# A change to a kernel

A Trainium2 kernel in Tile. Each change is traced through the code before it is run; then its result is given, and at the end why.

## The inputs

The reference program's inputs, by name, type and shape:

~~~text
L0_attn_x: float32 [32, 512, 256]
L0_attn_Wq: float32 [256, 256]
L0_attn_bq: float32 [256]
L0_attn_Wk: float32 [256, 256]
L0_attn_bk: float32 [256]
L0_attn_Wv: float32 [256, 256]
L0_attn_bv: float32 [256]
L0_attn_Wp: float32 [256, 256]
L0_attn_bp: float32 [256]
L0_attn_Wo: float32 [256, 256]
L0_attn_bo: float32 [256]
L0_attn_u: float32 [1, 16, 1, 16]
L0_attn_v: float32 [1, 16, 1, 16]
L0_ffn_gate_w: float32 [256, 8]
L0_ffn_w1: float32 [8, 256, 1024]
L0_ffn_w2: float32 [8, 1024, 256]
~~~

## The kernel

This version passes the check below.

~~~python
from collections import deque
from contextlib import ExitStack
import numpy as np
import concourse.bass as bass
from concourse import mybir
from concourse._compat import with_exitstack
from concourse.masks import make_identity
F32 = mybir.dt.float32
F32R = mybir.dt.float32r
BF16 = mybir.dt.bfloat16
U32 = mybir.dt.uint32
AF = mybir.ActivationFunctionType
ALU = mybir.AluOpType
AX = mybir.AxisListType
PSUM = bass.MemoryType.PSUM
DRAM = bass.MemoryType.DRAM
P = 128
EPS = 1e-5
BQ, BK, U, V, BP = range(5)
Q_SLOTS = (0, 0, 0, 1, 1, 2)
K_SLOTS = (0, 1, 2, 0, 1, 0)
SLOTS = 6
GELU_A = 0.7978845608028654
GELU_B = 0.044715
@with_exitstack
def attn_moe_kernel(
    ctx: ExitStack,
    tc,
    x: bass.AP,
    wq: bass.AP,
    wk: bass.AP,
    wv: bass.AP,
    wp: bass.AP,
    wo: bass.AP,
    bv: bass.AP,
    bo: bass.AP,
    cols: bass.AP,
    hmask: bass.AP,
    sinu: bass.AP,
    gate_w: bass.AP,
    w1: bass.AP,
    w2: bass.AP,
    out: bass.AP,
):
    nc = tc.nc
    B, S, D = x.shape
    E, _, FF = w1.shape
    H, HD = 16, 16
    NB = S // P
    DC = D // P
    FC = FF // P
    CAP = 2 * S // E
    RW = D + E
    VW = HD + 1
    assert (S, D, E, CAP, FC) == (512, 256, 8, P, 8) and B % 16 == 0
    const = ctx.enter_context(tc.tile_pool(name="const", bufs=1))
    dram = ctx.enter_context(tc.tile_pool(name="dram", bufs=1, space=DRAM))
    ident = const.tile([P, P], F32, name="ident")
    make_identity(nc, ident)
    cl = const.tile([P, 5, 2], F32, name="cl")
    nc.sync.dma_start(cl, cols)
    bvb = const.tile([P, D], F32, name="bvb")
    nc.sync.dma_start(bvb, bv.partition_broadcast(P))
    bob = const.tile([P, 1, D], F32, name="bob")
    nc.sync.dma_start(bob[:, 0, :], bo.partition_broadcast(P))
    qb = const.tile([P, DC], F32, name="qb")
    nc.vector.tensor_tensor(qb, cl[:, BQ, :], cl[:, U, :], ALU.add)
    nc.vector.tensor_scalar(qb, qb, 0.25, None, ALU.mult)
    idx = [const.tile([P, P], U32, name=f"idx_{k}") for k in range(B // 16)]
    rows = [dram.tile([S, RW], F32, name=f"rows_{b}", tag=f"rows_{b}") for b in range(B)]
    moe = [dram.tile([S, D], F32, name=f"moe_{b}", tag=f"moe_{b}") for b in range(B)]
    park = [dram.tile([S, D], F32, name=f"park_{b}", tag=f"park_{b}") for b in range(B)]
    wts = {
        n: [const.tile([P, DC, D], F32R, name=f"{n}_{h}") for h in ("hi", "lo")]
        for n in ("wq", "wk", "wv", "wo")
    }
    pst = const.tile([SLOTS * HD + 3, H, S], BF16, name="pst")
    qst = [const.tile([SLOTS * HD + 3, 4, S], BF16, name=f"qst_{i}") for i in range(3)]
    kst = [const.tile([SLOTS * HD, 4, S], BF16, name=f"kst_{i}") for i in range(3)]
    for t in qst:
        nc.vector.memset(t[SLOTS * HD :], 1.0)
    vts = [const.tile([P, NB, H * VW + 15], F32, name=f"vt_{i}") for i in range(2)]
    for t in vts:
        nc.gpsimd.memset(t, 1.0)
    with ExitStack() as ph:
        sp = ph.enter_context(tc.tile_pool(name="set", bufs=2))
        s1 = ph.enter_context(tc.tile_pool(name="set1", bufs=1))
        ps = ph.enter_context(tc.tile_pool(name="ps_set", bufs=2, space=PSUM))
        def headwise(t):
            return t.rearrange("p k (h c x) -> p k c h x", h=8, c=2)
        for name, src in (("wq", wq), ("wk", wk), ("wv", wv), ("wo", wo)):
            raw = sp.tile([P, DC, D], F32, tag="wraw", name=f"{name}_raw")
            nc.sync.dma_start(raw, src.rearrange("(c p) d -> p c d", p=P))
            if name in ("wq", "wk"):
                srt = sp.tile([P, DC, 2, 8, HD], F32, tag="wsrt", name=f"{name}_srt")
                for k in range(DC):
                    nc.vector.tensor_scalar(
                        srt[:, k], headwise(raw)[:, k], 0.25 if name == "wq" else 1.0, None,
                        ALU.mult,
                    )
                raw = srt.rearrange("p k c h x -> p k (c h x)")
            hi, lo = wts[name]
            nc.vector.tensor_copy(hi, raw)
            nc.vector.tensor_tensor(lo, raw, hi.bitcast(F32), ALU.subtract)
        raw = sp.tile([P, DC, D], F32, tag="wraw", name="wp_raw")
        nc.sync.dma_start(raw, wp.rearrange("(c p) d -> p c d", p=P))
        wps = sp.tile([P, DC, 2, 8, HD], F32, tag="wsrt", name="wp_srt")
        for k in range(DC):
            nc.vector.tensor_copy(wps[:, k], headwise(raw)[:, k])
        sn = s1.tile([P, DC, S], F32, name="sn")
        nc.sync.dma_start(sn, sinu.rearrange("(c p) s -> p c s", p=P))
        hm = s1.tile([P, DC, H], F32, name="hm")
        nc.sync.dma_start(hm, hmask)
        vmu = s1.tile([P, DC], F32, name="vmu")
        nc.vector.tensor_tensor(vmu, cl[:, V, :], cl[:, U, :], ALU.subtract)
        def thirds(src, n, name):
            parts = []
            for i in range(3):
                t = s1.tile([n, S], BF16, name=f"{name}_{i}")
                nc.vector.tensor_copy(t, src)
                if i < 2:
                    nc.vector.tensor_tensor(src, src, t, ALU.subtract)
                parts.append(t)
            return parts
        posT = []
        for c in range(DC):
            pp = ps.tile([P, S], F32, tag="pp", name=f"pp_{c}")
            for dc in range(DC):
                nc.tensor.matmul(
                    pp, wps[:, dc, c].rearrange("p h x -> p (h x)"), sn[:, dc, :],
                    start=(dc == 0), stop=(dc == DC - 1),
                )
            t = s1.tile([P, S], F32, name=f"posT_{c}")
            nc.vector.tensor_scalar(t, pp, cl[:, BP, c : c + 1], None, ALU.add)
            posT.append(t)
            nc.vector.tensor_scalar(hm[:, c, :], hm[:, c, :], vmu[:, c : c + 1], None, ALU.mult)
        pc = ps.tile([P, S], F32, tag="pp", name="pcr")
        for c in range(DC):
            nc.tensor.matmul(pc[:H], hm[:, c, :], posT[c], start=(c == 0), stop=(c == DC - 1))
        cr = s1.tile([H, S], F32, name="cr")
        nc.vector.tensor_copy(cr, pc[:H])
        crd = dram.tile([3, H, S], BF16, name="crd")
        for i, t in enumerate(thirds(cr, H, "crp")):
            nc.sync.dma_start(crd[i], t)
        nc.sync.dma_start(pst[SLOTS * HD :], crd)
        pv = pst.rearrange("p (h c) s -> p c h s", c=2)
        for c in range(DC):
            pd = dram.tile([3, P, S], BF16, name=f"posd_{c}")
            for i, t in enumerate(thirds(posT[c], P, f"posp_{c}")):
                nc.sync.dma_start(pd[i], t)
            for sl in range(SLOTS):
                nc.sync.dma_start(
                    pv[sl * HD : (sl + 1) * HD, c], pd[K_SLOTS[sl]].rearrange("(h p) s -> p h s", p=HD)
                )
    m1 = ctx.enter_context(tc.tile_pool(name="m1", bufs=1))
    m2 = ctx.enter_context(tc.tile_pool(name="m2", bufs=2))
    m3 = ctx.enter_context(tc.tile_pool(name="m3", bufs=3))
    psc = ctx.enter_context(tc.tile_pool(name="sc", bufs=4))
    pet = ctx.enter_context(tc.tile_pool(name="et", bufs=5))
    dsc = ctx.enter_context(tc.tile_pool(name="dsc", bufs=3, space=DRAM))
    ps_s = ctx.enter_context(tc.tile_pool(name="ps_s", bufs=3, space=PSUM))
    ps_t = ctx.enter_context(tc.tile_pool(name="ps_t", bufs=2, space=PSUM))
    ps_h = ctx.enter_context(tc.tile_pool(name="ps_h", bufs=2, space=PSUM))
    ps_a = ctx.enter_context(tc.tile_pool(name="ps_a", bufs=1, space=PSUM))
    G = 2
    def routing():
        with ExitStack() as ph:
            r1 = ph.enter_context(tc.tile_pool(name="rt1", bufs=1))
            r2 = ph.enter_context(tc.tile_pool(name="rt2", bufs=2))
            gw = r1.tile([P, DC, E], F32, name="gw")
            nc.sync.dma_start(gw, gate_w.rearrange("(c p) e -> p c e", p=P))
            neghalf = r1.tile([P, G * NB], F32, name="neghalf")
            nc.gpsimd.memset(neghalf, -0.5)
            zero = r1.tile([P, NB, D], F32, name="zero")
            nc.gpsimd.memset(zero, 0.0)
            keys = r1.tile([P, S], F32, name="keys")
            nc.gpsimd.iota(
                keys, [[-1, S]], base=S, channel_multiplier=0, allow_small_or_imprecise_dtypes=True
            )
            prs = [r1.tile([P, NB, 16, E], F32, name=f"pr_{k}") for k in range(B // 16)]
            def route(g):
                xg = r2.tile([P, G, NB, RW], F32, tag="xg", name=f"xg_{g}")
                for b in range(G):
                    nc.sync.dma_start(
                        xg[:, b, :, :D], x[g * G + b].rearrange("(t p) d -> p t d", p=P)
                    )
                    nc.gpsimd.dma_start(moe[g * G + b].rearrange("(t p) d -> p t d", p=P), zero)
                st = r2.tile([P, G * NB, 6], F32, tag="st", name=f"st_{g}")
                mv = r2.tile([P, G * NB, 2], F32, tag="mv", name=f"mv_{g}")
                for i in range(G * NB):
                    nc.vector.bn_stats(st[:, i, :], xg[:, i // NB, i % NB, :D])
                    nc.vector.bn_aggr(mv[:, i, :], st[:, i, :])
                    if i % 4 == 3:
                        yield 1600
                var = r2.tile([P, G * NB], F32, tag="var", name=f"var_{g}")
                nc.vector.tensor_scalar(var, mv[:, :, 1], EPS, None, ALU.add)
                rstd = r2.tile([P, G * NB], F32, tag="rstd", name=f"rstd_{g}")
                nc.gpsimd.tensor_tensor(rstd, var, neghalf, ALU.pow)
                yield 400
                logits = ps_a.tile([P, NB, G, E], F32, tag="acc", name=f"lg_{g}")
                for b in range(G):
                    for h in range(2):
                        for t in range(2 * h, 2 * h + 2):
                            i = b * NB + t
                            nc.vector.tensor_scalar(
                                xg[:, b, t, :D], xg[:, b, t, :D], mv[:, i, 0:1],
                                rstd[:, i : i + 1], ALU.subtract, ALU.mult,
                            )
                        pt = ps_h.tile([P, DC, 256], F32, tag="h", name=f"rxT_{g}_{b}_{h}")
                        for dc in range(DC):
                            for t in range(2):
                                nc.tensor.transpose(
                                    pt[:, dc, t * P : (t + 1) * P],
                                    xg[:, b, 2 * h + t, dc * P : (dc + 1) * P], ident,
                                )
                        xnT = r2.tile([P, DC, 256], F32, tag="xnT", name=f"rxnT_{g}_{b}_{h}")
                        nc.scalar.copy(xnT, pt)
                        for t in range(2):
                            for dc in range(DC):
                                nc.tensor.matmul(
                                    logits[:, 2 * h + t, b, :], xnT[:, dc, t * P : (t + 1) * P],
                                    gw[:, dc, :], start=(dc == 0), stop=(dc == DC - 1),
                                )
                        yield 1400
                pr = r2.tile([P, NB * G, E], F32, tag="pr", name=f"prg_{g}")
                lf = logits.rearrange("p t b e -> p (t b) e")
                red = r2.tile([P, NB * G, 1], F32, tag="red", name=f"red_{g}")
                nc.vector.tensor_reduce(red, lf, AX.X, ALU.max)
                nc.vector.tensor_tensor(pr, lf, red.to_broadcast([P, NB * G, E]), ALU.subtract)
                nc.scalar.activation(pr, pr, AF.Exp)
                tot = r2.tile([P, NB * G, 1], F32, tag="tot", name=f"tot_{g}")
                nc.vector.tensor_reduce(tot, pr, AX.X, ALU.add)
                nc.vector.reciprocal(tot, tot)
                k, g0 = divmod(g * G, 16)
                prk = prs[k][:, :, g0 : g0 + G, :]
                nc.vector.tensor_tensor(
                    prk, pr.rearrange("p (t b) e -> p t b e", t=NB),
                    tot.rearrange("p (t b) o -> p t b o", t=NB).to_broadcast([P, NB, G, E]),
                    ALU.mult,
                )
                for b in range(G):
                    nc.vector.tensor_scalar(xg[:, b, :, D:], prk[:, :, b, :], 0.5, None, ALU.mult)
                    nc.sync.dma_start(
                        rows[g * G + b].rearrange("(t p) d -> p t d", p=P), xg[:, b]
                    )
                yield 1600
            def choose(k):
                plane = ps_h.tile([P, NB, P], F32, tag="h", name=f"plane_{k}")
                for t in range(NB):
                    nc.tensor.transpose(
                        plane[:, t, :], prs[k][:, t].rearrange("p b e -> p (b e)"), ident
                    )
                left = r2.tile([P, S], F32, tag="left", name=f"left_{k}")
                nc.vector.tensor_copy(left, plane.rearrange("p t q -> p (t q)"))
                yield 800
                for r in range(CAP // 8):
                    m8 = r2.tile([P, 8], F32, tag="m8", name=f"m8_{k}_{r}")
                    nc.vector.max(m8, left)
                    rest = r2.tile([P, S], F32, tag="left", name=f"left_{k}_{r}")
                    nc.vector.match_replace(rest, m8, left, -1.0)
                    left = rest
                    yield 1200
                key = r2.tile([P, S], F32, tag="left", name=f"key_{k}")
                nc.vector.scalar_tensor_tensor(key, left, 0.0, keys, ALU.is_lt, ALU.mult)
                top = r1.tile([P, P], F32, tag="top", name=f"top_{k}")
                for r in range(CAP // 8):
                    m8 = top[:, r * 8 : r * 8 + 8]
                    nc.vector.max(m8, key)
                    if r + 1 < CAP // 8:
                        rest = r2.tile([P, S], F32, tag="left", name=f"key_{k}_{r}")
                        nc.vector.match_replace(rest, m8, key, -1.0)
                        key = rest
                    yield 1200
                nc.vector.tensor_scalar(top, top, -1.0, float(S), ALU.mult, ALU.add)
                pt = ps_h.tile([P, P], F32, tag="h", name=f"ptop_{k}")
                nc.tensor.transpose(pt, top, ident)
                nc.vector.tensor_copy(idx[k], pt)
                yield 400
            for g in range(B // G):
                yield from route(g)
                if g == 0:
                    yield None
                if (g + 1) * G % 16 == 0:
                    yield from choose(g * G // 16)
    def halves(src, name, pool=None):
        pool = pool or m1
        hi = pool.tile([P, 2, 256], F32R, tag="hi", name=f"{name}_hi")
        nc.scalar.copy(hi, src)
        lo = pool.tile([P, 2, 256], F32R, tag="lo", name=f"{name}_lo")
        nc.vector.tensor_tensor(lo, src, hi.bitcast(F32), ALU.subtract)
        return hi, lo
    def product(dst, pairs, first=True, last=True):
        n = len(pairs)
        for i, ((lh, ll), (rh, rl)) in enumerate(pairs):
            nc.tensor.matmul(dst, lh, rh, start=first and i == 0, stop=False)
            nc.tensor.matmul(dst, lh, rl, start=False, stop=False)
            nc.tensor.matmul(dst, ll, rh, start=False, stop=last and i == n - 1)
    PASS = 330
    parts = {}
    def project(b):
        qp = m1.tile([P, 3, 2, S], BF16, tag="qp", name=f"qp_{b}")
        kp = m1.tile([P, 3, 2, S], BF16, tag="kp", name=f"kp_{b}")
        vt = vts[b % 2]
        parts[b] = (qp, kp)
        src = rows[b].rearrange("(t p) d -> p t d", p=P)
        for h in range(2):
            xr = m3.tile([P, 2, RW], F32, tag="xr", name=f"pxr_{b}_{h}")
            nc.gpsimd.dma_start(xr, src[:, 2 * h : 2 * h + 2])
            yield 0
            px = ps_h.tile([P, 2, 256], F32, tag="h", name=f"pxT_{b}_{h}")
            for dc in range(DC):
                for t in range(2):
                    nc.tensor.transpose(
                        px[:, dc, t * P : (t + 1) * P], xr[:, t, dc * P : (dc + 1) * P], ident
                    )
            xh, xl = halves(px, f"px_{b}_{h}")
            yield 440
            cs = slice(h * 256, h * 256 + 256)
            for name, dst, bias in (("wq", qp, qb), ("wk", kp, cl[:, BK, :])):
                wh, wl = wts[name]
                pq = ps_h.tile([P, 2, 256], F32, tag="h", name=f"p{name}_{b}_{h}")
                for c in range(2):
                    fs = slice(c * P, (c + 1) * P)
                    product(
                        pq[:, c, :],
                        [((wh[:, dc, fs], wl[:, dc, fs]), (xh[:, dc, :], xl[:, dc, :]))
                         for dc in range(DC)],
                    )
                r = m1.tile([P, 2, 256], F32, tag="res", name=f"r{name}_{b}_{h}")
                for c in range(2):
                    nc.scalar.activation(
                        dst[:, 0, c, cs], pq[:, c, :], AF.Identity, bias=bias[:, c : c + 1]
                    )
                    nc.vector.scalar_tensor_tensor(
                        r[:, c, :], pq[:, c, :], bias[:, c : c + 1], dst[:, 0, c, cs],
                        ALU.add, ALU.subtract,
                    )
                nc.scalar.copy(dst[:, 1, :, cs], r)
                nc.vector.tensor_tensor(dst[:, 2, :, cs], r, dst[:, 1, :, cs], ALU.subtract)
                yield 4 * PASS
            wh, wl = wts["wv"]
            pv = ps_h.tile([P, 2, 256], F32, tag="h", name=f"pv_{b}_{h}")
            for t in range(2):
                ts = slice(t * P, (t + 1) * P)
                product(
                    pv[:, t, :],
                    [((xh[:, dc, ts], xl[:, dc, ts]), (wh[:, dc, :], wl[:, dc, :]))
                     for dc in range(DC)],
                )
            for t in range(2):
                nc.vector.tensor_tensor(
                    vt[:, 2 * h + t, : H * VW].rearrange("p (h d) -> p h d", d=VW)[:, :, :HD],
                    pv[:, t, :].rearrange("p (h d) -> p h d", d=HD),
                    bvb.rearrange("p (h d) -> p h d", d=HD), ALU.add,
                )
            yield 4 * PASS
    def stack(u):
        b, w = divmod(u, 4)
        for dst, src, slots in ((qst[u % 3], parts[b][0], Q_SLOTS), (kst[u % 3], parts[b][1], K_SLOTS)):
            dv = dst.rearrange("p (i c) s -> p i c s", c=2)
            for i in range(2):
                r0 = (2 * w + i) * HD
                for sl in range(SLOTS):
                    nc.sync.dma_start(
                        dv[sl * HD : (sl + 1) * HD, i], src[r0 : r0 + HD, slots[sl]]
                    )
    attn = {}
    parked, summed = set(), set()
    def merge(u, pav):
        b, w = divmod(u, 4)
        if w == 0:
            attn[b] = m1.tile([P, NB, D], F32, tag="attn", name=f"attn_{b}")
        pt = ps_h.tile([P, NB, 4, 32], F32, tag="h", name=f"pavT_{u}")
        for t in range(NB):
            nc.tensor.transpose(
                pt[:, t].rearrange("p j d -> p (j d)"), pav[:, t * P : (t + 1) * P], ident
            )
        rs = m2.tile([P, NB, 4, 1], F32, tag="rs", name=f"rs_{u}")
        nc.vector.reciprocal(rs, pt[:, :, :, HD : HD + 1])
        nc.vector.tensor_tensor(
            attn[b][:, :, 64 * w : 64 * w + 64].rearrange("p t (j d) -> p t j d", d=HD),
            pt[:, :, :, :HD], rs.to_broadcast([P, NB, 4, HD]), ALU.mult,
        )
        yield 440
        if w == 3:
            yield from finish(b)
    def finish(b):
        at = attn.pop(b)
        wh, wl = wts["wo"]
        for h in range(2):
            sl = slice(2 * h * P, (2 * h + 2) * P)
            xb = m2.tile([P, 2, D], F32, tag="xb", name=f"xb_{b}_{h}")
            nc.gpsimd.dma_start(xb, x[b, sl].rearrange("(t p) d -> p t d", p=P))
            nc.gpsimd.tensor_tensor(xb, xb, bob.to_broadcast([P, 2, D]), ALU.add)
            pa = ps_h.tile([P, 2, 256], F32, tag="h", name=f"paT_{b}_{h}")
            for c in range(2):
                for t in range(2):
                    nc.tensor.transpose(
                        pa[:, c, t * P : (t + 1) * P], at[:, 2 * h + t, c * P : (c + 1) * P], ident
                    )
            ah, al = halves(pa, f"pa_{b}_{h}")
            yield 440
            po = ps_h.tile([P, 2, 256], F32, tag="h", name=f"po_{b}_{h}")
            for t in range(2):
                ts = slice(t * P, (t + 1) * P)
                product(
                    po[:, t, :],
                    [((ah[:, c, ts], al[:, c, ts]), (wh[:, c, :], wl[:, c, :])) for c in range(2)],
                )
            nc.vector.tensor_tensor(xb, po, xb, ALU.add)
            nc.gpsimd.dma_start(park[b][sl].rearrange("(t p) d -> p t d", p=P), xb)
            yield 4 * PASS
        parked.add(b)
        if b in summed:
            yield from final(b)
    def final(b):
        for h in range(2):
            sl = slice(2 * h * P, (2 * h + 2) * P)
            mo = spare().tile([P, 2, D], F32, tag="wraw", name=f"mo_{b}_{h}")
            nc.gpsimd.dma_start(mo, moe[b][sl].rearrange("(t p) d -> p t d", p=P))
            xb = m2.tile([P, 2, D], F32, tag="xb", name=f"xf_{b}_{h}")
            nc.gpsimd.dma_start(xb, park[b][sl].rearrange("(t p) d -> p t d", p=P))
            mb = m2.tile([P, 2, D], BF16, tag="y", name=f"mb_{b}_{h}")
            nc.vector.tensor_copy(mb, mo)
            nc.vector.tensor_tensor(xb, xb, mb, ALU.add)
            nc.sync.dma_start(out[b, sl].rearrange("(t p) d -> p t d", p=P), xb)
            yield 0
    lent = []
    def spare():
        return lent[0]
    def experts():
        w1p = ctx.enter_context(tc.tile_pool(name="w1p", bufs=1))
        lent.append(w1p)
        g3 = ctx.enter_context(tc.tile_pool(name="g3", bufs=3))
        pwt = ctx.enter_context(tc.tile_pool(name="wt", bufs=FC))
        jobs = [(e, p) for e in range(E) for p in range(B // 2)]
        wtile = {}
        def load(e, f):
            raw = w1p.tile([P, 2, 256], F32, tag="wraw", name=f"wraw_{e}_{f}")
            nc.gpsimd.dma_start(
                raw[:, 0, :].rearrange("p (c q) -> p c q", c=DC),
                w1[e].rearrange("(c p) f -> p c f", p=P)[:, :, f * P : (f + 1) * P],
            )
            nc.gpsimd.dma_start(raw[:, 1, :], w2[e, f * P : (f + 1) * P, :])
            hi = pwt.tile([P, 2, 256], F32R, tag="whi", name=f"whi_{e}_{f}")
            lo = pwt.tile([P, 2, 256], F32R, tag="wlo", name=f"wlo_{e}_{f}")
            nc.scalar.copy(hi, raw)
            nc.vector.tensor_tensor(lo, raw, hi.bitcast(F32), ALU.subtract)
            wtile[e, f] = (hi, lo)
        def gather(e, p):
            xr = m3.tile([P, 2, RW], F32, tag="xr", name=f"xg_{e}_{p}")
            for i in range(2):
                b = 2 * p + i
                r = b % 16 * E + e
                nc.gpsimd.indirect_dma_start(
                    out=xr[:, i, :], out_offset=None, in_=rows[b][:, :],
                    in_offset=bass.IndirectOffsetOnAxis(ap=idx[b // 16][:, r : r + 1], axis=0),
                )
            return xr
        def transposed(e, p, xr):
            px = ps_h.tile([P, 2, 256], F32, tag="h", name=f"xT_{e}_{p}")
            for dc in range(DC):
                for i in range(2):
                    nc.tensor.transpose(
                        px[:, dc, i * P : (i + 1) * P], xr[:, i, dc * P : (dc + 1) * P], ident
                    )
            return halves(px, f"x_{e}_{p}", m2)
        def hidden(e, p, fp, xh, xl):
            ph = ps_h.tile([P, 2, 256], F32, tag="h", name=f"h_{e}_{p}_{fp}")
            for k in range(2):
                wh, wl = wtile[e, 2 * fp + k]
                product(
                    ph[:, k, :],
                    [((wh[:, 0, dc * P : (dc + 1) * P], wl[:, 0, dc * P : (dc + 1) * P]),
                      (xh[:, dc, :], xl[:, dc, :])) for dc in range(DC)],
                )
            s = m2.tile([P, 2, 256], F32, tag="gs", name=f"gs_{e}_{p}_{fp}")
            nc.scalar.activation(s, ph, AF.Square)
            nc.vector.scalar_tensor_tensor(s, s, 1.0 / GELU_B, ph, ALU.add, ALU.mult)
            nc.scalar.activation(s, s, AF.Tanh, scale=GELU_A * GELU_B)
            nc.vector.scalar_tensor_tensor(s, s, 1.0, ph, ALU.add, ALU.mult)
            gh = g3.tile([P, 2, 256], F32R, tag="gh", name=f"gh_{e}_{p}_{fp}")
            nc.scalar.copy(gh, s)
            gl = g3.tile([P, 2, 256], F32R, tag="gl", name=f"gl_{e}_{p}_{fp}")
            nc.gpsimd.tensor_tensor(gl, s, gh.bitcast(F32), ALU.subtract)
            return gh, gl
        def back(e, p, fp, acc, g):
            gh, gl = g
            for k in range(2):
                wh, wl = wtile[e, 2 * fp + k]
                for i in range(2):
                    ts = slice(i * P, (i + 1) * P)
                    product(
                        acc[:, i, :], [((gh[:, k, ts], gl[:, k, ts]), (wh[:, 1, :], wl[:, 1, :]))],
                        first=(fp == 0 and k == 0 and i == 0), last=(fp == FC // 2 - 1 and k == 1 and i == 1),
                    )
        for f in range(FC):
            load(0, f)
        NF = FC // 2
        LAG = 2
        rows_of, xs, accs, gs = {0: gather(0, 0)}, {}, {}, {}
        xs[0] = transposed(0, 0, rows_of[0])
        yield 440
        for i in range(len(jobs) * NF + LAG):
            n, fp = divmod(i, NF)
            if n < len(jobs):
                e, p = jobs[n]
                if fp == 0 and n + 1 < len(jobs):
                    rows_of[n + 1] = gather(*jobs[n + 1])
                gs[i] = hidden(e, p, fp, *xs[n])
                yield 4 * PASS
                if fp == 2 and n + 1 < len(jobs):
                    xs[n + 1] = transposed(*jobs[n + 1], rows_of[n + 1])
                    yield 440
                if fp == NF - 1:
                    del xs[n]
            if i < LAG:
                continue
            n, fp = divmod(i - LAG, NF)
            e, p = jobs[n]
            if fp == 0:
                accs[n] = ps_a.tile([P, 2, 256], F32, tag="acc", name=f"acc_{e}_{p}")
            back(e, p, fp, accs[n], gs.pop(i - LAG))
            if p == B // 2 - 1 and e + 1 < E:
                for k in range(2):
                    load(e + 1, 2 * fp + k)
            if fp == NF - 1:
                acc, xr = accs.pop(n), rows_of.pop(n)
                for k in range(2):
                    b = 2 * p + k
                    r = b % 16 * E + e
                    y = m2.tile([P, D], F32, tag="y", name=f"y_{e}_{b}")
                    nc.scalar.activation(
                        y, acc[:, k, :], AF.Copy, scale=xr[:, k, D + e : D + e + 1]
                    )
                    nc.gpsimd.indirect_dma_start(
                        out=moe[b][:, :],
                        out_offset=bass.IndirectOffsetOnAxis(ap=idx[b // 16][:, r : r + 1], axis=0),
                        in_=y, in_offset=None, compute_op=ALU.add,
                    )
            yield 4 * PASS
            if fp == NF - 1 and e == E - 1:
                for b in (2 * p, 2 * p + 1):
                    summed.add(b)
                    if b in parked:
                        yield from final(b)
    def background():
        yield from router
        yield from experts()
    first_queue = deque()
    router = routing()
    second = background()
    credit = 0.0
    def fill(ns, drain=False):
        nonlocal credit
        credit += ns
        while first_queue and (drain or credit > 0):
            c = next(first_queue[0], None)
            if c is None:
                first_queue.popleft()
            else:
                credit -= c
        while credit > 0 and not drain:
            c = next(second, None)
            if c is None:
                credit = 0.0
                break
            credit -= c
    NU = 4 * B
    NS = NU * NB
    FILL = 980.0
    raws, stgs, scs, ets, pavs = {}, {}, {}, {}, {}
    def head_of(u, j):
        return 4 * (u % 4) + j
    def positions(s):
        n, j = divmod(s, 4)
        u, rb = divmod(n, NB)
        if (rb, j) == (0, 0):
            raws[u] = dsc.tile([4, S, S + 1], F32, tag="raw", name=f"raw_{u}")
        if j % 2 == 0:
            stgs[0] = m2.tile([P, 2, S + 1], F32, tag="stg", name=f"stg_{n}_{j}")
            nc.gpsimd.memset(stgs[0][:, :, 0:1], 0.0)
        stg = stgs[0]
        pp = ps_s.tile([P, S], F32, tag="s", name=f"pp_{n}_{j}")
        nc.tensor.matmul(
            pp, qst[u % 3][:, j, rb * P : (rb + 1) * P], pst[:, head_of(u, j), :],
            start=True, stop=True,
        )
        nc.scalar.copy(stg[:, j % 2, 1:], pp)
        if j % 2 == 1:
            nc.scalar.dma_start(
                raws[u][j - 1 : j + 1, rb * P : (rb + 1) * P, :].rearrange("j p s -> p j s"), stg
            )
    def fetch(pair):
        n, p = divmod(pair, 2)
        u, rb = divmod(n, NB)
        shifted = raws[u].rearrange("j r s -> j (r s)")[:, S:].rearrange("j (r s) -> r j s", s=S)
        sc = psc.tile([P, 2, S], F32, tag="sc", name=f"sc_{n}_{p}")
        nc.sync.dma_start(sc, shifted[rb * P : (rb + 1) * P, 2 * p : 2 * p + 2])
        scs[pair] = sc
    def scores(s):
        n, j = divmod(s, 4)
        u, rb = divmod(n, NB)
        sc = scs[s // 2][:, j % 2, :]
        pc = ps_s.tile([P, S], F32, tag="s", name=f"pc_{n}_{j}")
        nc.tensor.matmul(
            pc, qst[u % 3][: SLOTS * HD, j, rb * P : (rb + 1) * P], kst[u % 3][:, j, :],
            start=True, stop=True,
        )
        mx = m3.tile([P, 1], F32, tag="mx", name=f"mx_{n}_{j}")
        nc.vector.tensor_tensor_reduce(sc, pc, sc, 1.0, -3.0e38, ALU.add, ALU.max, mx)
        nc.vector.tensor_scalar(sc, sc, mx, None, ALU.subtract)
    def exponents(s):
        n, j = divmod(s, 4)
        half = n % 2
        sc = scs[s // 2][:, j % 2, :]
        if half == 0:
            ets[j] = pet.tile([P, NB, 256], F32, tag="et", name=f"et_{n}_{j}")
        pt = ps_t.tile([P, NB, P], F32, tag="t", name=f"pt_{n}_{j}")
        for t in range(NB):
            nc.tensor.transpose(pt[:, t, :], sc[:, t * P : (t + 1) * P], ident)
        nc.scalar.activation(ets[j][:, :, half * P : half * P + P], pt, AF.Exp)
        if j % 2 == 1:
            del scs[s // 2]
        return ets[j]
    def weigh(n, et):
        u, rb = divmod(n, NB)
        vt = vts[u // 4 % 2]
        pav = ps_h.tile([P, 256], F32, tag="h", name=f"pav_{n}")
        for t in range(NB):
            for j in range(4):
                h0 = head_of(u, j) * VW
                nc.tensor.matmul(
                    pav[32 * j : 32 * j + 32, :], vt[:, t, h0 : h0 + 32], et[j][:, t, :],
                    start=(t == 0), stop=(t == NB - 1),
                )
        if rb == 1:
            pavs[0] = m1.tile([P, S], F32, tag="pav", name=f"pavs_{n}")
        nc.vector.tensor_copy(pavs[0][:, (rb // 2) * 256 : (rb // 2) * 256 + 256], pav)
        if rb == NB - 1:
            first_queue.append(merge(u, pavs[0]))
    while next(router) is not None:
        pass
    for _ in project(0):
        pass
    stack(0)
    LEAD = 16
    pending = None
    for s in range(-LEAD, 4 * NS + 1):
        if s % LEAD == 0:
            fill(0, drain=True)
            u = s // LEAD
            if u + 2 < NU:
                stack(u + 2)
            if (u + 3) % 4 == 0 and u + 3 < NU:
                first_queue.append(project((u + 3) // 4))
        if 0 <= s + 2 < 4 * NS:
            scores(s + 2)
        if 0 <= s < 4 * NS:
            exponents(s)
        if s + LEAD < 4 * NS:
            positions(s + LEAD)
        if s % 2 == 1 and 0 <= (s - 1) // 2 + 4 < 2 * NS:
            fetch((s - 1) // 2 + 4)
        if pending:
            weigh(*pending)
            pending = None
        if s >= 0 and s % 8 == 7:
            pending = (s // 4, dict(ets))
        fill(FILL)
    fill(0, drain=True)
    for _ in second:
        pass
    fill(0, drain=True)
def _sinusoids(seq: int, dim: int) -> np.ndarray:
    pos = np.arange(seq, dtype=np.float32)
    idx = np.arange(dim // 2, dtype=np.float32)
    inv_freq = np.float32(1.0) / np.float32(10000.0) ** (np.float32(2.0) * idx / np.float32(dim))
    ang = pos[:, None] * inv_freq[None, :]
    return np.ascontiguousarray(np.concatenate([np.sin(ang), np.cos(ang)], axis=-1).T)
def kernel(**inputs):
    import concourse.bacc as bacc
    import concourse.tile as tile
    from concourse.bass_utils import run_bass_kernel_spmd as run
    given = {k.split("_", 1)[1]: np.ascontiguousarray(v) for k, v in inputs.items()}
    a = {k.removeprefix("attn_").removeprefix("ffn_"): v for k, v in given.items()}
    columns = [
        a[k].reshape(8, 2, 16).transpose(0, 2, 1).reshape(P, 2) for k in ("bq", "bk", "u", "v", "bp")
    ]
    head = 2 * (np.arange(P)[:, None] // 16) + np.arange(2)[None, :]
    hmask = np.where(head[:, :, None] == np.arange(16), np.float32(0.25), np.float32(0.0))
    arrays = {k: a[k] for k in ("x", "Wq", "Wk", "Wv", "Wp", "Wo", "bv", "bo")}
    arrays["cols"] = np.ascontiguousarray(np.stack(columns, axis=1))
    arrays["hmask"] = np.ascontiguousarray(hmask.astype(np.float32))
    arrays["sinu"] = _sinusoids(a["x"].shape[1], a["x"].shape[2])
    arrays |= {k: a[k] for k in ("gate_w", "w1", "w2")}
    arrays = {f"in_{k}": v for k, v in arrays.items()}
    nc = bacc.Bacc("TRN2", target_bir_lowering=False, num_devices=1)
    args = [
        nc.dram_tensor(k, v.shape, mybir.dt.from_np(v.dtype), kind="ExternalInput").ap()
        for k, v in arrays.items()
    ]
    out = nc.dram_tensor("out_0", a["x"].shape, F32, kind="ExternalOutput").ap()
    with tile.TileContext(nc) as tc:
        attn_moe_kernel(tc, *args, out)
    r = run(nc, [arrays], core_ids=[0])
    return r.results[0]["out_0"]
~~~

## The check

Each version is built for the chip and then run in the instruction-level simulator with its race detector on. The run must end, and the outputs must be finite and agree with the reference within bounds. A version can fail by a data race, a semaphore race, a deadlock, NaN or inf, wrong values, a read of memory that it has not written, or a refusal by the build. The simulator fills memory that was never written with NaN and refuses most reads of bytes that still belong to an earlier tile. Tile gives a tile its slot at its first write; tiles of one tag take their slots in the order in which the code first writes them, while other ready work may be reordered; a deadlock over slots is found when the kernel is built.

## Change 1, to the kernel above

~~~diff
--- before.py
+++ after.py
@@ -701,7 +701,7 @@
         for k, v in arrays.items()
     ]
     out = nc.dram_tensor("out_0", a["x"].shape, F32, kind="ExternalOutput").ap()
-    with tile.TileContext(nc) as tc:
+    with tile.TileContext(nc, linearize=True) as tc:
         attn_moe_kernel(tc, *args, out)
     r = run(nc, [arrays], core_ids=[0])
     return r.results[0]["out_0"]
~~~

### Trace

1. The diff has one hunk, in `kernel()`: `tile.TileContext(nc)` becomes `tile.TileContext(nc, linearize=True)`. No shape, tag, bank, index or instruction changes. The touched thing is the order in which every traced instruction is issued. The option's body is not printed; its name is read as keeping the traced order, so ready work can no longer overtake.

2. Legality and data. No operand is added, no buffer is resized, and no wait is written by hand. Dependencies are still tracked, so a race would need an untracked access, and nothing here creates one. What changes is slot supply. A tile gets its slot at its first write. If the earlier tile's last reader is traced after that write, only reordering can free the slot. The question for each tag is therefore whether traced order ever needs more live tiles than `bufs`.

3. Expert weights: `pwt` has 8 slots per tag. `load(e + 1, 2 * fp + k)` is traced after `back` has used weights 2fp and 2fp+1 of the last job. First trip: 8 loads. At the change of expert each load follows the last reader of the slot it takes, and `hidden` reads it two trips later. This fits in order.

4. `gh`/`gl`, `bufs=3`: at trip i `hidden` writes gs[i], with i-1 and i-2 live, then `back` pops i-2. That is three live, so it fits. `acc`, `bufs=1`: created at lagged fp 0 and last read at lagged fp 3, before the next one. The router's logits all precede `experts()`. It fits.

5. m1 `hi`/`lo`, `qp`, `kp`: `project` and `finish` run one after another in `first_queue`, so `hi` never overlaps. `stack(u + 2)` for u=4b+1 reads qp_b before `project(b + 1)` is appended. These close.

6. `pav`: `pavs[0] = m1.tile([P, S], F32, tag="pav", ...)` has one slot. `weigh` first writes it when rb is 1, and the reader is `merge(u, pavs[0])`, queued at rb 3. Is each merge traced before the next pav's first write? `pending` is set at s%8==7, so n=1 is weighed at s=8, n=3 at s=16, n=5 at s=24.

7. Trip s=16: u=1, the drain empties the queue, `stack(3)` runs, and (1+3)%4==0 appends `project(1)`. Only later in the same trip does `weigh(3, ...)` append `merge(0, ...)`, behind the project.

8. Credit: each earlier fill ends with credit at or below 0, because `second` runs while it is positive. The eight fills at s=16..23 add at most 8*980 = 7840. The project's yields accumulate per half 0, 440, 1760, 3080, 4400, so 8800 in all. At 7480 the last segment may start; it leaves credit at 7840-8800 = -960. `merge(0)` has therefore not been started by the end of s=23.

9. Trip s=24: `weigh(5, ...)` comes before that trip's `fill`. rb=1, so a new pav tile is made and `nc.vector.tensor_copy(pavs[0][:, ...], pav)` is its first write. The only slot still belongs to the tile of n=1 and n=3, whose transposes in `merge(0)` are traced at a later fill. In traced order the copy waits for the transposes and the transposes stand behind the copy: a cycle. Without linearizing, the merge may go ahead while the copy waits, with the second `ps_h` slot free for pavT_0.

10. Does this depend on B? B is at least 16, so NU is at least 64 and u=1 always appends the project. A debt in credit delays the merge further. The cycle is certain.

11. `xr`, `bufs=3`: job n is read for scaling at i=4n+5, while n+2 is gathered at i=4n+4, so three are live across some yields. A `project` load traced in that gap needs a fourth slot. This is a second possible cycle of the same kind, much later.

12. `mx`, `sc` and `et`: `mx` is used at once. `et` has 5 slots and `ets[j]` is replaced at even n. At s=8 (j=0) et_2_0 is first written in `exponents(8)`, before `weigh(1)` in that trip reads the four old tiles; four plus one is five, so it fits, and the weigh precedes s=9.

13. Ranking: the pav cycle at s=24 comes first and is certain under traced order; nothing wrong in value or unwritten is met before it, since slots are assigned at the build. The forecast is a deadlock over slots, found when the kernel is built. The remaining doubt is the unprinted meaning of the option.

Verdict before the run: it deadlocks (chance of passing: 6 in 100).

### Result

The version deadlocked.

~~~text
DeadlockException: Deadlock detected!
Tile pavs_5_1643 (needed by I-1644, InstTensorCopy from kernel.py::639) is waiting for a slot of tag 'pav' of pool 'm1' (bufs=1); all of that tag's slots are held by pavs_1_1120.
If the tiles on a line above must be live at the same time, raise bufs= for their tag or give some of them another tag.
  line 704, in kernel: with tile.TileContext(nc, linearize=True) as tc:
~~~

## Trying a fix

Step 9 found it: `pavs_5_1643` is trip 24's tile, I-1644 its copy, and `pavs_1_1120` holds the only `pav` slot. The merge must precede the unstarted project. Step 11's `xr` slip is mended too, by gathering after job n-1's scaling.

~~~diff
--- before.py
+++ after.py
@@ -506,5 +506,5 @@
             if n < len(jobs):
                 e, p = jobs[n]
-                if fp == 0 and n + 1 < len(jobs):
+                if fp == 2 and n + 1 < len(jobs):
                     rows_of[n + 1] = gather(*jobs[n + 1])
                 gs[i] = hidden(e, p, fp, *xs[n])
@@ -639,5 +639,5 @@
         nc.vector.tensor_copy(pavs[0][:, (rb // 2) * 256 : (rb // 2) * 256 + 256], pav)
         if rb == NB - 1:
-            first_queue.append(merge(u, pavs[0]))
+            first_queue.appendleft(merge(u, pavs[0]))
     while next(router) is not None:
         pass
~~~

The merge now heads a freshly drained queue, so its transposes are traced within the eight fills before the next `pav` copy; only a `w == 0` merge passes a project, so `finish` never interleaves with it. Gathering at `fp == 2` leaves at most two expert `xr` tiles plus one from `project`, within three. No space is added. The remaining risk is another hidden slot cycle or unprinted behaviour of `linearize`. Chance of passing: 82 in 100.

The patched version passed the check.

The run confirms both edits together under forced order, in the simulator and not on a chip. The patch cures the slot cycle: the reader is now traced before the next tile's copy, and `linearize=True` stays. It gives up two trips of lead for each gather after the first, and `project` starts behind one merge. The `xr` hunk was not tested alone, so its need is unproven. A second `pav` slot is another place to mend, if space allows.

## Why change 1 failed

Deciding rule: a tile gets its slot at its first write, as stated with the check, so under traced order, when all of the tag's slots are held, the last reader of an old tile that holds one has to be traced before that write. That the option keeps traced order is inferred from its name and borne out by the message. Before the change, reordering let the merge go ahead of the waiting copy.

On a chip. The build stops while the instructions are being ordered, so no program exists and nothing reaches a chip.

The trace in hindsight. Steps 6 to 9 decided it, and they hold. Steps 2 and 13 rest on the option's name, since its body is left out; the result bears out that it keeps traced order closely enough to form this cycle. Step 11's possible second cycle was never reached: the first failure stopped the build before it, and the patched version moves the gather past the scaling, so the run does not show whether that cycle would have formed.

To carry over. When a change forces traced order on a Tile kernel, check for each tag that the old tile's last reader is traced before the first write that needs its slot; where generators are interleaved, count the work queued ahead of that reader.
